# First layer-norm chunk normalised on ScalarE, and the attention V projection moved to the head-output PSUM bank

A Trainium2 kernel in raw Bass, reviewed for correctness before it was run.

## The reference

~~~python
import numpy as np
import jax
import jax.numpy as jnp
def _softmax(x, axis=-1):
    return jax.nn.softmax(x, axis=axis)
def _gelu(x):
    return jax.nn.gelu(x, approximate=True)
def _silu(x):
    return jax.nn.silu(x)
def _sigmoid(x):
    return jax.nn.sigmoid(x)
def _layernorm(x, axis=-1, eps=1e-05):
    m = jnp.mean(x, axis=axis, keepdims=True)
    v = jnp.var(x, axis=axis, keepdims=True)
    return (x - m) / jnp.sqrt(v + eps)
def _scatter_add(tgt, idx, src, axis=0):
    return tgt.at[idx].add(src)
def _segment_sum(src, seg, n):
    return jax.ops.segment_sum(src, seg, n)
kernel_name = 'mk_macaron_d1_jaxref_r8_b32a26'
def setup_inputs(seed: int=0):
    np.random.seed(seed)
    _w = jnp.asarray
    def _L0_attn_setup():
        import jax, jax.numpy as jnp
        import numpy as np
        D_MODEL = 256
        N_HEADS = 16
        HEAD_DIM = D_MODEL // N_HEADS
        ROPE_THETA = 10000.0
        BATCH = 2
        SEQ_LEN = 256
        def _apply_rope(x):
            S = x.shape[2]
            inv_freq = 1.0 / ROPE_THETA ** (jnp.arange(0, HEAD_DIM, 2, dtype=jnp.float32) / HEAD_DIM)
            t = jnp.arange(S, dtype=jnp.float32)
            freqs = jnp.outer(t, inv_freq)
            cos = jnp.cos(freqs)
            sin = jnp.sin(freqs)
            x1 = x[..., 0::2]
            x2 = x[..., 1::2]
            rot = jnp.stack([x1 * cos - x2 * sin, x1 * sin + x2 * cos], axis=-1)
            return rot.reshape(x.shape)
        key = jax.random.key(seed)
        ks = jax.random.split(key, 5)
        scale = 1.0 / np.sqrt(D_MODEL)
        x = jax.random.normal(ks[0], (BATCH, SEQ_LEN, D_MODEL), dtype=jnp.float32)
        Wq = jax.random.normal(ks[1], (D_MODEL, D_MODEL), dtype=jnp.float32) * scale
        Wk = jax.random.normal(ks[2], (D_MODEL, D_MODEL), dtype=jnp.float32) * scale
        Wv = jax.random.normal(ks[3], (D_MODEL, D_MODEL), dtype=jnp.float32) * scale
        Wo = jax.random.normal(ks[4], (D_MODEL, D_MODEL), dtype=jnp.float32) * scale
        return {'x': x, 'Wq': Wq, 'Wk': Wk, 'Wv': Wv, 'Wo': Wo}
    _L0_attn_in = _L0_attn_setup()
    def _L0_ffn_setup():
        import jax, jax.numpy as jnp
        import numpy as np
        EPS = 1e-08
        def _bit_quant(w):
            scale = jnp.maximum(jnp.mean(jnp.abs(w)), EPS)
            w_ternary = jnp.clip(jnp.round(w / scale), -1.0, 1.0)
            return w + jax.lax.stop_gradient(w_ternary - w)
        key = jax.random.key(seed)
        k = jax.random.split(key, 5)
        emb, dff = (256, 1024)
        B, S = (4, 256)
        x = jax.random.normal(k[0], (B, S, emb), dtype=jnp.float32)
        w1 = jax.random.normal(k[1], (dff, emb), dtype=jnp.float32) * 0.02
        b1 = jax.random.normal(k[2], (dff,), dtype=jnp.float32) * 0.02
        w2 = jax.random.normal(k[3], (emb, dff), dtype=jnp.float32) * 0.02
        b2 = jax.random.normal(k[4], (emb,), dtype=jnp.float32) * 0.02
        return {'x': x, 'w1': w1, 'b1': b1, 'w2': w2, 'b2': b2}
    _L0_ffn_in = _L0_ffn_setup()
    _d = {'L0_attn_x': _L0_attn_in['x'], 'L0_attn_Wq': _L0_attn_in['Wq'], 'L0_attn_Wk': _L0_attn_in['Wk'], 'L0_attn_Wv': _L0_attn_in['Wv'], 'L0_attn_Wo': _L0_attn_in['Wo'], 'L0_ffn_w1': _L0_ffn_in['w1'], 'L0_ffn_b1': _L0_ffn_in['b1'], 'L0_ffn_w2': _L0_ffn_in['w2'], 'L0_ffn_b2': _L0_ffn_in['b2']}
    _x0 = _d['L0_attn_x']
    _d['L0_attn_x'] = jax.random.normal(jax.random.fold_in(jax.random.key(seed), 1), (16, 256, 256), dtype=_x0.dtype)
    del _x0
    return _d
def reference(L0_attn_x, L0_attn_Wq, L0_attn_Wk, L0_attn_Wv, L0_attn_Wo, L0_ffn_w1, L0_ffn_b1, L0_ffn_w2, L0_ffn_b2):
    def _L0_attn_ref(x, Wq, Wk, Wv, Wo):
        import jax, jax.numpy as jnp
        import numpy as np
        D_MODEL = 256
        N_HEADS = 16
        HEAD_DIM = D_MODEL // N_HEADS
        ROPE_THETA = 10000.0
        BATCH = 2
        SEQ_LEN = 256
        def _apply_rope(x):
            S = x.shape[2]
            inv_freq = 1.0 / ROPE_THETA ** (jnp.arange(0, HEAD_DIM, 2, dtype=jnp.float32) / HEAD_DIM)
            t = jnp.arange(S, dtype=jnp.float32)
            freqs = jnp.outer(t, inv_freq)
            cos = jnp.cos(freqs)
            sin = jnp.sin(freqs)
            x1 = x[..., 0::2]
            x2 = x[..., 1::2]
            rot = jnp.stack([x1 * cos - x2 * sin, x1 * sin + x2 * cos], axis=-1)
            return rot.reshape(x.shape)
        B, S, _ = x.shape
        q = (x @ Wq.T).reshape(B, S, N_HEADS, HEAD_DIM).transpose(0, 2, 1, 3)
        k = (x @ Wk.T).reshape(B, S, N_HEADS, HEAD_DIM).transpose(0, 2, 1, 3)
        v = (x @ Wv.T).reshape(B, S, N_HEADS, HEAD_DIM).transpose(0, 2, 1, 3)
        q = _apply_rope(q)
        k = _apply_rope(k)
        scores = jnp.einsum('bhqd,bhkd->bhqk', q, k) / np.sqrt(HEAD_DIM).astype(np.float32)
        causal = jnp.tril(jnp.ones((S, S), dtype=bool))
        scores = jnp.where(causal, scores, -jnp.inf)
        attn = jax.nn.softmax(scores, axis=-1)
        out = jnp.einsum('bhqk,bhkd->bhqd', attn, v)
        out = out.transpose(0, 2, 1, 3).reshape(B, S, N_HEADS * HEAD_DIM)
        return out @ Wo.T
    def _L0_ffn_ref(x, w1, b1, w2, b2):
        import jax, jax.numpy as jnp
        import numpy as np
        EPS = 1e-08
        def _bit_quant(w):
            scale = jnp.maximum(jnp.mean(jnp.abs(w)), EPS)
            w_ternary = jnp.clip(jnp.round(w / scale), -1.0, 1.0)
            return w + jax.lax.stop_gradient(w_ternary - w)
        w1q = _bit_quant(w1)
        w2q = _bit_quant(w2)
        h = jnp.einsum('bsd,fd->bsf', x, w1q) + b1
        h = jax.nn.gelu(h, approximate=False)
        return jnp.einsum('bsf,df->bsd', h, w2q) + b2
    x = L0_attn_x
    x = x + 0.5 * _L0_ffn_ref(_layernorm(x, axis=-1), L0_ffn_w1, L0_ffn_b1, L0_ffn_w2, L0_ffn_b2)
    x = x + _L0_attn_ref(_layernorm(x, axis=-1), L0_attn_Wq, L0_attn_Wk, L0_attn_Wv, L0_attn_Wo)
    x = x + 0.5 * _L0_ffn_ref(_layernorm(x, axis=-1), L0_ffn_w1, L0_ffn_b1, L0_ffn_w2, L0_ffn_b2)
    return x
_drawn_inputs = setup_inputs
def setup_inputs(seed=0):
    import zlib
    import numpy as np
    out = dict(_drawn_inputs(seed))
    spreads = {}
    factors = {'L0_attn_Wq': 8.0,
     'L0_attn_Wk': 8.0,
     'L0_attn_Wv': 8.0,
     'L0_attn_Wo': 8.0,
     'L0_ffn_b1': 8.0,
     'L0_ffn_b2': 200.0}
    for name, (base, spread) in spreads.items():
        noise = np.random.default_rng([zlib.crc32(name.encode()), seed]).standard_normal(out[name].shape)
        drawn = base * np.exp(spread * noise) if base else spread * noise
        out[name] = jnp.asarray(drawn.astype(out[name].dtype))
    for name, factor in factors.items():
        out[name] = (out[name] * factor).astype(out[name].dtype)
    return out
~~~

## The kernel before

This version passed the check below.

Parts that the change does not touch are left out, as marked.

~~~python
import concourse.bass as bass
from concourse import mybir
from collections import namedtuple
from contextlib import ExitStack
import numpy as np
F32 = mybir.dt.float32
F32R = mybir.dt.float32r
BF16 = mybir.dt.bfloat16
ALU = mybir.AluOpType
ACT = mybir.ActivationFunctionType
AX = mybir.AxisListType
P = 128
BATCH, SEQ, D, F, HEADS = 16, 256, 256, 1024, 16
HD = D // HEADS
KC = D // P
FC = F // P
AHEAD, BEGUN = 7, 4
TILES = BATCH * SEQ // P
CT = 4
CHUNKS = TILES // CT
LAST = CHUNKS - 1
CN = CT * P
QT = SEQ // P
GROUPS = HEADS // 4
BY_ACT = (0, 2, 4, 7)
BY_DVE = (1, 3, 5, 6)
MORE_BY_ACT = FC - len(BY_ACT)
LN_EPS = 1e-5
QUANT_EPS = 1e-8
MASKED = -1e30
PARTS = 3
SLOTS = 6
HALF_ARRAY = 64
HALVES = P // HALF_ARRAY
FENCE = SEQ // HALF_ARRAY - 1
SPLIT = SLOTS * HD
SCORED = FENCE + SPLIT
ROWS = SCORED + PARTS
def macaron_kernel(nc, x, w1t, b1, w2t, b2, wqk, wv, wo, rope_cos, rope_sin, out):
    ctx = ExitStack()
    with ctx:
        def sb(name, shape, dt=F32):
            return ctx.enter_context(nc.sbuf_tensor(name, shape, dt))
        def bank(name):
            return ctx.enter_context(nc.psum_tensor(name, [P, 512], F32))
        def sem(name):
            return ctx.enter_context(nc.semaphore(name))
        banks = [bank(f"bank{i}") for i in range(8)]
        scratch = nc.dram_tensor("qk_slots", (BATCH, 2, SLOTS, 2, HD // 2, HEADS, SEQ), BF16, kind="Internal").ap()
        rden_dram = nc.dram_tensor("rden_slots", (BATCH, 2, 4 * KC * SEQ), F32, kind="Internal").ap()
        heads_dram = nc.dram_tensor("head_slots", (BATCH, 2, 4, 2 * HD, KC * SEQ), F32, kind="Internal").ap()
        res = sb("res", [P, TILES, D])
        w1q = sb("w1q", [P, KC, F], F32R)
        w2q = sb("w2q", [P, FC, D], F32R)
# ... lines 55 to 60 left out
        sin_t = sb("sin_t", [P, 2, SEQ])
        ident = sb("ident", [P, P])
        ident_b = sb("ident_b", [P, P], BF16)
        mask_qk = sb("mask_qk", [P, P], BF16)
        mask_kq = sb("mask_kq", [P, P], BF16)
        ones_mean = sb("ones_mean", [P, P])
        att_t = [sb(f"att_t{n}", [P, KC, SEQ], F32R) for n in ("_hi", "_lo")]
        pad_cols = sb("pad_cols", [P, HD])
        stats = sb("stats", [P, CT, 6])
        both = sb("both", [P, CT, 2])
        apart = sb("apart", [P, CT])
        variance = sb("variance", [P, CT])
        mean = sb("mean", [P, CT])
        minus_half = sb("minus_half", [P, CT])
        rstd = sb("rstd", [P, CT])
        xn = sb("xn", [P, CT, D])
        xt_hi, xt_lo = sb("xt_hi", [P, KC, CN], F32R), sb("xt_lo", [P, KC, CN], F32R)
        wsum = sb("wsum", [P, 32])
        wsum2 = sb("wsum2", [P, 4])
        wtot = sb("wtot", [P, 2])
        thr = sb("thr", [P, 2, 2])
        w1_in, w2_in = [sem(f"w1_in{k}") for k in range(KC)], sem("w2_in")
        bias_in, attw_in, x_in = sem("bias_in"), sem("attw_in"), sem("x_in")
        const_ready, b2_ready = sem("const_ready"), sem("b2_ready")
        attw_hi, attw_lo = sem("attw_hi"), sem("attw_lo")
        s_fold, s_fold2, s_tot, s_mean, s_thr, s_low1, s_low, s_quant = (sem(n) for n in (
            "w1_fold", "w2_fold", "w_tot", "w_mean", "w_thr", "w1_low", "w2_low", "w_quant"))
        ln_stat, ln_mom, ln_rstd, xn_ready = (sem(n) for n in (
            "ln_stat", "ln_mom", "ln_rstd", "xn_ready"))
        xt_ps, xt_hi_s, xt_lo_s = sem("xt_ps"), sem("xt_hi_s"), sem("xt_lo_s")
        h_ready, g_ready, ghi_s, ghi_act, glo_s = sem("h_ready"), sem("g_ready"), sem("ghi_s"), sem("ghi_act"), sem("glo_s")
        y_ready, y_done, xb_ready = sem("y_ready"), sem("y_done"), sem("xb_ready")
        out_s, wo_done = sem("out_s"), sem("att_wo_done")
        by_cos, by_sin, rot, rest = (sb(n, [P, 2, 2 * SEQ]) for n in ("by_cos", "by_sin", "rot", "rest"))
        few = by_cos[0:PARTS, 0, :].bitcast(BF16)
        fence_q, fence_k, minus_rows = (few[:, i * SEQ:(i + 1) * SEQ] for i in range(3))
        rows_in = [sem(f"att_rows_in{p}") for p in range(2)]
        parts = [sb("parts0", [P, 2, PARTS, 2 * SEQ], BF16)]
        den, rden = (sb(n, [P, 2, KC * SEQ * 4 // P]) for n in ("den", "rden"))
        o_sb, att, rden_rows = (sb(n, [P, KC * SEQ]) for n in ("o_sb", "att", "rden_rows"))
        turning = Turning(scratch, by_cos, by_sin, rot, rest, parts,
                          *(sem("qkv_" + n) for n in ("qk_ready", "rope", "rot", "top", "rest", "mid", "low")),
                          [[sem(f"qkv_{t}_stored{p}") for t in "qk"] for p in range(2)])
        def normaliser(pool, step, done, n, tiles):
            t = slice(0, tiles)
            mean_e, mean_o = stats[:, t, 1], stats[:, t, 4]
            pool.tensor_tensor(both[:, t, :], stats[:, t, 1:3], stats[:, t, 4:6], ALU.add).then_inc(step, 1)
            pool.tensor_tensor(apart[:, t], mean_e, mean_o, ALU.subtract).then_inc(step, 1)
            pool.wait_ge(step, 5 * n + 2)
            pool.tensor_tensor(apart[:, t], apart[:, t], apart[:, t], ALU.mult).then_inc(step, 1)
            pool.tensor_scalar(variance[:, t], both[:, t, 1], 4.0 / D, 4.0 * LN_EPS, ALU.mult, ALU.add).then_inc(step, 1)
            pool.tensor_scalar(mean[:, t], both[:, t, 0], 0.5, None, ALU.mult)
            pool.wait_ge(step, 5 * n + 4)
            pool.tensor_tensor(variance[:, t], variance[:, t], apart[:, t], ALU.add).then_inc(step, 1)
            pool.wait_ge(step, 5 * n + 5)
            pool.tensor_tensor(rstd[:, t], variance[:, t], minus_half[:, t], ALU.pow).then_inc(done, 1)
            pool.wait_ge(done, 2 * n + 1)
            pool.tensor_tensor(rstd[:, t], rstd[:, t], rstd[:, t], ALU.add).then_inc(done, 1)
        def moments(pool, n):
            pool.wait_ge(ln_stat, CT * n + CT)
            normaliser(pool, ln_mom, ln_rstd, n, CT)
        def ln_stats(c):
            for t in range(CT):
                nc.vector.bn_stats(stats[:, t, :], res[:, CT * c + t, :]).then_inc(ln_stat, 1)
        def ln_apply(dve, c, n):
            dve.wait_ge(ln_rstd, 2 * n + 2)
            for t in range(CT):
                nc.vector.tensor_scalar(xn[:, t, :], res[:, CT * c + t, :], mean[:, t:t + 1], rstd[:, t:t + 1],
                                        ALU.subtract, ALU.mult).then_inc(xn_ready, 1)
        def transpose_x(pe, n):
            pe.wait_ge(xn_ready, CT * n + CT)
            pe.wait_ge(xt_lo_s, KC * n)
            for k in range(KC):
# ... lines 134 to 140 left out
        def split_xt(dve, n, hi=xt_hi, lo=xt_lo):
            for k in range(KC):
                dve.wait_ge(xt_hi_s, KC * n + k + 1)
                nc.vector.tensor_tensor(lo[:, k, :], banks[k][:], hi[:, k, :].bitcast(F32), ALU.subtract)\
                  .then_inc(xt_lo_s, 1)
        def hidden(c, f, to, x=(xt_hi, xt_lo)):
            for i, (k, part) in enumerate((k, part) for part in x for k in range(KC)):
                last = nc.tensor.matmul(to[:], w1q[:, k, f * P:(f + 1) * P], part[:, k, :], start=i == 0, stop=i == 2 * KC - 1)
# ... lines 149 to 180 left out
        def feed_forward(phase):
# ... lines 182 to 185 left out
            with ExitStack() as stack:
                def sb(name, shape, dt=F32):
                    return stack.enter_context(nc.sbuf_tensor(name, shape, dt))
# ... lines 189 to 197 left out
                else:
                    g_lo = sb("g_lo1", [P, FC, CN], F32R)
                    sb("not_used1", [P, 10 * F // 4 - 64, 4])
                    g, g_hi = sb("g1", [P, FC, CN]), sb("g_hi1", [P, FC, CN], F32R)
                def gelu(act, gc, f, of):
                    act.wait_ge(h_ready, FC * gc + f + 1)
                    nc.scalar.activation(g[:, f, :], of[:], ACT.Gelu, bias=b1c[:, f:f + 1]).then_inc(g_ready, 1)
                def cast_by_act(act, gc, f):
                    act.wait_ge(g_ready, 4 + FC * gc + f + 1)
# ... lines 207 to 220 left out
                def threshold(m):
                    nc.vector.wait_ge(s_mean, m + 1)
                    nc.vector.tensor_scalar(thr[:, m, 0:1], y_bank[m][:, 0:1], QUANT_EPS, 0.5, ALU.max, ALU.mult).then_inc(s_thr, 1)
                    nc.vector.wait_ge(s_thr, 2 * m + 1)
                    nc.vector.tensor_scalar(thr[:, m, 1:2], thr[:, m, 0:1], -1.0, None, ALU.mult).then_inc(s_thr, 1)
                def sync(sp):
                    if phase == 0:
                        def load_x(c):
                            sp.dma_start(res[:, bass.ts(c, CT), :], x[bass.ts(c, CN), :].rearrange("(t p) d -> p t d", p=P))\
                              .then_inc(x_in, 16)
                        load_x(0)
# ... lines 232 to 245 left out
                            load_x(c)
                        sp.wait_ge(attw_in, 80)
                    else:
                        with sp.Fori(0, LAST) as c:
                            sp.wait_ge(y_done, CT * (base + c) + CT + 2)
                            sp.dma_start(out[bass.ts(c, CN), :].rearrange("(t p) d -> p t d", p=P), res[:, bass.ts(c, CT), :])\
                              .then_inc(out_s, 16)
                        for t in range(CT * LAST, CT * CHUNKS):
                            sp.wait_ge(y_done, CT * base + t + 1 + 2)
                            sp.dma_start(out[t * P:(t + 1) * P, :], res[:, t, :]).then_inc(out_s, 16)
                        sp.wait_ge(out_s, 16 * (LAST + CT))
                def gpsimd(pool):
                    if phase == 0:
                        constants(pool)
                        moments(pool, 0)
                        pool.wait_ge(bias_in, 32)
                        pool.tensor_scalar(b2h[:], b2f[:], 0.5, None, ALU.mult).then_inc(b2_ready, 1)
                        pool.wait_ge(b2_ready, 1)
                        pool.wait_ge(s_quant, 1)
                    def residual(c):
                        pool.wait_ge(xn_ready, CT * (norm + c) + CT)
                        pool.tensor_tensor(res[:, bass.ts(c, CT), :], res[:, bass.ts(c, CT), :],
                                           b2h[:].unsqueeze(1).broadcast_to([P, CT, D]), ALU.add).then_inc(xb_ready, 1)
                    residual(0)
                    if phase == 0:
                        moments(pool, 1)
                        residual(1)
                        for n, (hi, lo, full, _) in enumerate(att_weights):
                            pool.wait_ge(attw_hi, n + 1)
                            pool.tensor_tensor(lo[:], full[:], hi[:].bitcast(F32), ALU.subtract).then_inc(attw_lo, 1)
                        pool.wait_ge(attw_lo, len(att_weights))
# ... lines 277 to 279 left out
                    if phase == 0:
                        moments(pool, CHUNKS)
                        for t in range(2):
                            pool.wait_ge(turning.rope_s, t + 1)
                            pool.tensor_tensor(rot[:, t, :], by_cos[:, t, :], by_sin[:, t, :], ALU.add).then_inc(turning.rot_s, 1)
                        for t in range(2):
                            pool.wait_ge(turning.mid_s, t + 1)
                            pool.tensor_tensor(parts[0][:, t, 2, :], rest[:, t, :], parts[0][:, t, 1, :], ALU.subtract)\
                                .then_inc(turning.low_s, 1)
                def vector(dve, of_last=None):
                    if phase == 0:
                        dve.sem_inc(y_done, 2)
                        dve.wait_ge(x_in, 16)
                        ln_stats(0)
                        for k in range(KC):
                            dve.wait_ge(w1_in[k], 16)
                            nc.vector.tensor_reduce(wsum[:, 16 * k:16 * k + 16], w1f[:, k, :].rearrange("p (a b) -> p a b", b=64),
                                                    AX.X, ALU.add, apply_absolute_value=True).then_inc(s_fold, 1)
                        dve.wait_ge(s_fold, 2)
                        nc.vector.tensor_reduce(wtot[:, 0:1], wsum[:], AX.X, ALU.add).then_inc(s_tot, 1)
                        ln_apply(dve, 0, 0)
                        threshold(0)
                        for half in range(2):
                            f = slice(half * F // 2, (half + 1) * F // 2)
                            if half == 0:
                                dve.wait_ge(s_thr, 2)
                            nc.vector.tensor_scalar(w1q[:, :, f], w1f[:, :, f], thr[:, 0, 1:2], None, ALU.is_lt).then_inc(s_low1, 1)
                            dve.wait_ge(s_low1, half + 1)
                            nc.vector.scalar_tensor_tensor(w1q[:, :, f], w1f[:, :, f], thr[:, 0, 0:1], w1q[:, :, f].bitcast(F32),
                                                           ALU.is_gt, ALU.subtract).then_inc(s_quant, 1)
                            if half == 0:
                                split_xt(dve, 0)
                        dve.wait_ge(s_fold2, 4)
                        nc.vector.tensor_reduce(wtot[:, 1:2], wsum2[:], AX.X, ALU.add).then_inc(s_tot, 1)
                        threshold(1)
                    def ternary_w2(k):
                        piece = slice(k * 512, (k + 1) * 512)
                        if k == 0:
                            dve.wait_ge(s_thr, 4)
                        nc.vector.tensor_scalar(tern[1][:, piece], raw[1][:, piece], thr[:, 1, 1:2], None, ALU.is_lt).then_inc(s_low, 1)
                        dve.wait_ge(s_low, k + 1)
                        nc.vector.scalar_tensor_tensor(tern[1][:, piece], raw[1][:, piece], thr[:, 1, 0:1],
                                                       tern[1][:, piece].bitcast(F32), ALU.is_gt, ALU.subtract)\
                          .then_inc(s_quant, 1)
                    def turn_first():
                        for rows in rows_in:
                            dve.wait_ge(rows, 48)
                        for t in range(2):
                            dve.wait_ge(turning.qk_ready, t + 1)
                            rope_products(nc, turning, banks[t], t, cos_t, sin_t).then_inc(turning.rope_s, 1)
                        for t in range(2):
                            dve.wait_ge(turning.top_s, t + 1)
                            nc.vector.tensor_tensor(rest[:, t, :], rot[:, t, :], parts[0][:, t, 0, :], ALU.subtract)\
                                .then_inc(turning.rest_s, 1)
                    def chunk(c, following, ahead, begun=0):
# ... lines 335 to 338 left out
                        late = phase == 1 and isinstance(c, int) and c < 3
                        y = y_bank + h_bank if closing else y_bank + y_bank
                        if closing:
                            ln_apply(dve, following, n)
# ... lines 343 to 365 left out
                        for t in range(CT):
# ... lines 367 to 378 left out
                            nc.vector.scalar_tensor_tensor(res[:, CT * c + t, :], y[t][:, 0:D], 0.5,
                                                           res[:, CT * c + t, :], ALU.mult, ALU.add).then_inc(y_done, 1)
                    if phase == 0:
                        dve.wait_ge(x_in, 32)
# ... lines 383 to 388 left out
                    else:
# ... lines 390 to 392 left out
                        with dve.Fori(3, LAST - 1) as c:
                            chunk(c, c + 1, c + 2)
                        chunk(LAST - 1, LAST, None)
                        chunk(LAST, None, None)
                    dve.wait_ge(y_done, CT * (base + CHUNKS) + 2)
                def scalar(act, of_last=None):
                    if phase == 0:
# ... lines 400 to 403 left out
                        act.dma_start(b2f[:], b2.partition_broadcast(P)).then_inc(bias_in, 16)
                    def chunk(c, more, to=xt_hi, begun=0):
                        gc = c + base
                        first = phase == 0 and isinstance(c, int) and c == 0
                        closing = phase == 0 and isinstance(c, int) and c == LAST
                        of = from_zero if begun else in_turn
                        for f in range(begun, FC):
                            gelu(act, gc, f, of[f])
                            if first and f > 0 or f - 1 in BY_ACT and f > begun:
                                cast_by_act(act, gc, f - 1)
                            if closing and f == FC // 2 - 1:
                                round_xt(act, c + norm + 1)
                        if first or FC - 1 in BY_ACT:
                            cast_by_act(act, gc, FC - 1)
                        if closing:
                            for t in range(2):
                                act.wait_ge(turning.rot_s, t + 1)
                                nc.scalar.copy(parts[0][:, t, 0, :], rot[:, t, :]).then_inc(turning.top_s, 1)
                            for t in range(2):
                                act.wait_ge(turning.rest_s, t + 1)
                                nc.scalar.copy(parts[0][:, t, 1, :], rest[:, t, :]).then_inc(turning.mid_s, 1)
                        elif more:
                            if phase == 1 and isinstance(c, int) and c < 3:
                                of_last.copy_att(act, c)
                            round_xt(act, c + norm + 1, to)
                    if phase == 0:
                        round_xt(act, 0)
                        act.wait_ge(w2_in, 32)
                        for k in range(4):
                            nc.scalar.activation(g[:, k, :], raw[1][:, k * 512:(k + 1) * 512], ACT.Abs,
                                                 accum_out=wsum2[:, k:k + 1]).then_inc(s_fold2, 1)
                        act.wait_ge(bias_in, 32)
                        act.wait_ge(s_fold2, 4)
                    if phase == 0:
                        chunk(0, True)
                        act.wait_ge(attw_in, 80)
                        for hi, _, full, _ in att_weights:
                            nc.scalar.copy(hi[:], full[:]).then_inc(attw_hi, 1)
                        with act.Fori(1, LAST - 1) as c:
                            chunk(c, True)
                        chunk(LAST - 1, True, last_hi)
                    else:
                        chunk(0, True, begun=BEGUN)
                        chunk(1, True)
# ... lines 448 to 450 left out
                    chunk(LAST, phase == 0)
                def tensor(pe, of_last=None):
                    def mean_of(m):
                        pe.wait_ge(s_tot, m + 1)
# ... lines 455 to 462 left out
                    def chunk(c, more):
# ... lines 464 to 466 left out
                        opening = phase == 1 and isinstance(c, int) and c == 0
                        into = from_zero if opening else in_turn
                        closing = phase == 0 and isinstance(c, int) and c == LAST
                        pe.wait_ge(xt_hi_s, KC * n + KC)
                        pe.wait_ge(xt_lo_s, KC * n + KC)
                        for f in range(FC):
# ... lines 473 to 480 left out
                            if phase == 1 and not opening and f == 3:
                                pe.wait_ge(wo_done, BATCH - 2 + c if isinstance(c, int) and c < 3 else BATCH + 1)
                            if opening:
                                pe.wait_ge(g_ready, 4 + FC * gc + f - 4)
# ... lines 485 to 564 left out
Q_RUNS = ((0, 0, 2), (2, 0, 3), (5, 0, 1))
K_RUNS = ((0, 0, 3), (3, 0, 1), (4, 0, 2))
STORES = 16 * len(Q_RUNS)
LOADS = 16 * 2
UNITS = 3 * GROUPS
HALF = HEADS // 2
FIRST, LOOPED, AFTER = -2, (4, 3), 17
PASSES = tuple((w, a, k) for w, a in ((0, 0), (0, 1), (1, 0)) for k in range(KC))
class Period:
    def __init__(self, p, par=None, pairs=None):
        self.p, self.known = p, pairs is None
        self.par = p % 2 if self.known else par
# ... lines 577 to 599 left out
Turning = namedtuple("Turning", "scratch by_cos by_sin rot rest parts qk_ready rope_s rot_s top_s rest_s mid_s low_s stored")
def qk_products(nc, to, t, w, x):
    for e in range(2):
        for n, (i, a, k) in enumerate(PASSES):
# ... lines 604 to 618 left out
def attention(nc, sem, banks, turning, res, wqk, wv, wo, cos_t, sin_t, ident, ident_b, mask_qk, mask_kq, att_t, o_sb, att, rden_rows, den, rden, rden_dram, heads_dram, rows_in, minus_rows,
# ... lines 620 to 633 left out
    with ExitStack() as ctx:
        def sb(name, shape, dt=F32):
            return ctx.enter_context(nc.sbuf_tensor(name, shape, dt))
# ... lines 637 to 657 left out
        def normed_heads(dve, p):
            dve.wait_ge(heads_in, 16 * (p.p - 2))
            dve.wait_ge(rden_in, 16 * (p.p - 2))
            nc.vector.tensor_tensor(att[:], att[:], rden_rows[:], ALU.mult).then_inc(normed, 1)
        def copy_att(act, p):
            act.wait_ge(normed, p.p - 2)
            nc.scalar.copy(att_t[0][:].rearrange("p k s -> p (k s)"), att[:]).then_inc(att_hi_s, 1)
        def low_att(dve, p):
            dve.wait_ge(att_hi_s, p.p - 2)
            nc.vector.tensor_tensor(att_t[1][:].rearrange("p k s -> p (k s)"), att[:],
                                    att_t[0][:].rearrange("p k s -> p (k s)").bitcast(F32), ALU.subtract).then_inc(att_lo_s, 1)
        def output(pe, p, to=mixed[1]):
            pe.wait_ge(att_lo_s, p.p - 2)
            if to is o_bank:
                pe.wait_ge(o_copied, 2 * BATCH)
            elif p.has(3):
                pe.wait_ge(v_done, p.p + 4)
            else:
                pe.wait_ge(wo_done, p.p - 2)
            for t in range(QT):
                for n, (w, a, k) in enumerate(PASSES):
                    last = nc.tensor.matmul(to[:, t * D:(t + 1) * D], att_t[a][:, k, t * P:(t + 1) * P], wo[w][:, k, :],
                                            start=n == 0, stop=n == len(PASSES) - 1)
            last.then_inc(wo_ready, 1)
        def add_output(dve, p, of=mixed[1]):
            b = p.p - 3
            dve.wait_ge(wo_ready, b + 1)
            nc.vector.tensor_tensor(res[:, bass.ts(b, QT), :], of[:].rearrange("p (t d) -> p t d", t=QT),
                                    res[:, bass.ts(b, QT), :], ALU.add).then_inc(wo_done, 1)
        def sync(sp):
            def load(p, h):
                b, par = p.p + 2, p.parity(2)
# ... lines 690 to 706 left out
            def store_heads(p, h):
                sp.wait_ge(o_copied, 2 * p.p + h)
                sp.dma_start(heads_dram[p.p - 1 + h, 1 - h].rearrange("j r s -> (j r) s"), o_sb[:]).then_inc(o_stored, 16)
            def load_den(p):
# ... lines 711 to 749 left out
        def gpsimd(pool):
            def pad(p):
                b, par = p.p + 1, p.parity(1)
                pool.wait_ge(v_done, b + 1)
                if p.has(-1):
                    pool.wait_ge(pv_done, 2 * p.p)
# ... lines 756 to 769 left out
            def rotate(p, t):
                b = p.p + 3
                pool.wait_ge(rope_s, 2 * b + t + 1)
                if p.has(2):
                    pool.wait_ge(rest_s, 2 * (b - 1) + t + 1)
# ... lines 775 to 813 left out
        def vector(dve, then):
# ... lines 815 to 828 left out
            def statistics(pair):
                for t in range(CT):
                    nc.vector.bn_stats(stats[:, t, :], res[:, CT * pair + t, :]).then_inc(stat_s, 1)
            def normalise(p):
                b, par = p.p + 4, p.parity(4)
# ... lines 834 to 836 left out
                for t in range(QT):
                    n = QT * par + t
                    nc.vector.tensor_scalar(xn[:, n, :], res[:, QT * b + t, :], mean[:, n:n + 1], rstd[:, n:n + 1],
                                            ALU.subtract, ALU.mult).then_inc(xn_s, 1)
            def rope(p):
                b = p.p + 3
                for t in range(2):
                    dve.wait_ge(qk_ready, 2 * b + t + 1)
                    if p.has(2):
                        dve.wait_ge(rot_s, 2 * (b - 1) + t + 1)
                    rope_products(nc, turning, mixed[t], t, cos_t, sin_t).then_inc(rope_s, 1)
            def take_rest(p, t):
                b, par = p.p + 3, p.parity(3)
# ... lines 850 to 908 left out
        def scalar(act, then):
            def copy_heads(p, h):
                act.wait_ge(pv_done, 2 * p.p + h)
                if p.has(-1):
                    act.wait_ge(o_stored, 16 * (2 * p.p + h - 1))
                nc.scalar.copy(o_sb[:], o_bank[:]).then_inc(o_copied, 1)
            def exponentials(p, h):
                for n in range(6 * h, 6 * h + 6):
                    g, u = n // 3, n % 3
                    if n == 6 * h and (p.has(-1) or h):
                        act.wait_ge(pv_done, 2 * p.p + h)
                    act.wait_ge(t_ready, UNITS * p.p + n + 1)
                    nc.scalar.activation(probs[g % 2][:, 512 * u:512 * u + 512], t_ring[n % 2][:], ACT.Exp, scale=0.25)\
                      .then_inc(t_done, 1)
            def top(p, t):
                b, par = p.p + 3, p.parity(3)
                act.wait_ge(rot_s, 2 * b + t + 1)
                if p.has(1):
                    act.wait_ge(stored[par][t], STORES * p.turn(3))
                nc.scalar.copy(parts[par][:, t, 0, :], rot[:, t, :]).then_inc(top_s, 1)
            def middle(p, t):
                b, par = p.p + 3, p.parity(3)
                act.wait_ge(rest_s, 2 * b + t + 1)
                nc.scalar.copy(parts[par][:, t, 1, :], rest[:, t, :]).then_inc(mid_s, 1)
            def copy_v(p, of=mixed[1]):
                b = p.p + 3
                act.wait_ge(v_ready, b + 1)
                nc.scalar.copy(v_all[:, bass.ts(b, QT), :].rearrange("p t d -> p (t d)"), of[:]).then_inc(v_done, 1)
            def copy_xt(p):
                act.wait_ge(xt_ps, p.p + 3)
                nc.scalar.copy(xt[p.parity(4)][0], mixed[0][:].rearrange("p (k n) -> p k n", k=KC)).then_inc(xt_hi_s, 1)
            def copy_max(p, h):
                act.wait_ge(mt_ps, 2 * (p.p + 1) + h + 1)
                if p.has(-1):
                    act.wait_ge(m_loaded[p.parity(1)][h], 16 * p.turn(1))
                if p.has(0):
                    act.wait_ge(m_loaded[p.parity(0)][h], 16 * (p.turn(0) + 1))
                nc.scalar.copy(mt[h][:], mt_bank[0:PARTS * HALF, 0:SEQ // 2].bitcast(BF16)).then_inc(mt_sb, 1)
            def step(p, h):
                last = p.known and p.p == BATCH
                if last and h == 0:
                    for f in (2, 3):
                        then.gelu(act, CHUNKS, f, banks[f])
                    then.cast_by_act(act, CHUNKS, 2)
                if p.has(-1) if h == 0 else p.has(0):
                    copy_heads(p, h)
                if p.has(0):
# ... lines 956 to 958 left out
                if h == 1:
                    if p.has(3):
                        top(p, 0)
                        top(p, 1)
                        copy_v(p)
                        middle(p, 0)
                    if p.has(4, 2):
# ... lines 966 to 980 left out
        def tensor(pe):
            def fence(to, mask):
                for c in range(HALVES):
                    c = bass.ts(c, HALF_ARRAY)
                    nc.tensor.matmul(to[c, :, c], ident_b[:, c], mask[:, c].unsqueeze(1).broadcast_to([P, to.shape[1], HALF_ARRAY]), start=True, stop=False, skip_group_check=True)
            def halves(to, weights, moving, stop):
                for c in range(HALVES):
                    c = bass.ts(c, HALF_ARRAY)
                    last = nc.tensor.matmul(to[c, :], weights[:, c], moving, start=False, stop=stop, skip_group_check=True)
                return last
            def S(p, n):
# ... lines 992 to 1002 left out
                if u == 0:
                    fence(r[:].rearrange("p (a k) -> p a k", a=4), mask_qk)
                    for j in range(4):
                        h = 4 * g + j
                        last = halves(r[:, j * P:(j + 1) * P], q[0:SCORED, h, 0:P], k[0:SCORED, h, 0:P], j == 3)
                else:
                    fence(r[:].rearrange("p (a k) -> p a k", a=2)[:, :, P:SEQ], mask_qk)
                    for j in range(2):
# ... lines 1011 to 1013 left out
            def T(p, n):
# ... lines 1015 to 1020 left out
                if u < 2:
                    fence(r[:].rearrange("p (a q) -> p a q", a=2)[:, :, 0:P], mask_kq)
                    for j in range(2):
                        h = 4 * g + 2 * u + j
                        last = halves(r[:, j * SEQ:(j + 1) * SEQ], k[0:ROWS, h, 0:P], q[0:ROWS, h, :], j == 1)
                else:
                    fence(r[:].rearrange("p (a q) -> p a q", a=4), mask_kq)
                    for j in range(4):
                        h = 4 * g + j
                        last = halves(r[:, j * P:(j + 1) * P], k[0:ROWS, h, P:SEQ], q[0:ROWS, h, P:SEQ], j == 3)
                last.then_inc(t_ready, 1)
            def PV(p, h):
                par = p.par
                pe.wait_ge(t_done, UNITS * p.p + 6 * h + 6)
                if h == 0:
                    pe.wait_ge(vp_ready, p.p + 1)
                if p.has(-1) or h:
                    pe.wait_ge(o_copied, 2 * p.p + h)
                for g in range(2):
                    o = o_bank[:, g * SEQ:(g + 1) * SEQ]
                    for j in range(4):
                        nc.tensor.matmul(o[32 * j:32 * j + 32, :], v_pad[par][:, 0, HALF * h + 4 * g + j, :],
                                         probs[g][:, j * SEQ:(j + 1) * SEQ], start=True, stop=False, skip_group_check=True)
                    for j in range(4):
                        last = nc.tensor.matmul(o[32 * j:32 * j + 32, P:SEQ], v_pad[par][:, 1, HALF * h + 4 * g + j, :],
                                                probs[g][:, 4 * SEQ + j * P:4 * SEQ + (j + 1) * P], start=False, stop=True,
                                                skip_group_check=True)
                last.then_inc(pv_done, 1)
            def MT(p, h):
                pe.wait_ge(max_s, 4 * (2 * (p.p + 1) + h) + 4)
                for t in range(QT):
                    last = nc.tensor.transpose(mt_bank[:, t * P // 2:(t + 1) * P // 2].bitcast(BF16),
                                               m_parts[:, t, :, :].rearrange("p a h -> p (a h)"), ident_b[:])
                last.then_inc(mt_ps, 1)
            def QK(p):
                b, par = p.p + 3, p.parity(3)
                for t in range(2):
                    if t == 0 and p.has(3, 2):
                        pe.wait_ge(xt_lo_s, b - 1)
                    if t == 1 and p.has(-4):
                        pe.wait_ge(wo_done, p.p - 2)
                    elif t == 1 and p.has(2, 1):
                        pe.wait_ge(v_done, b)
                    qk_products(nc, mixed[t], t, wqk, xt[par]).then_inc(qk_ready, 1)
            def V(p, to=mixed[1]):
                b, par = p.p + 3, p.parity(3)
                pe.wait_ge(rope_s, 2 * b + 2)
                for t in range(QT):
                    for n, (w, a, k) in enumerate(PASSES):
                        last = nc.tensor.matmul(to[:, t * D:(t + 1) * D], xt[par][a][:, k, t * P:(t + 1) * P], wv[w][:, k, :],
                                                start=n == 0, stop=n == len(PASSES) - 1)
                last.then_inc(v_ready, 1)
            def XT(p):
                b, par = p.p + 4, p.parity(4)
                pe.wait_ge(xn_s, QT * (b - 1))
                pe.wait_ge(rope_s, 2 * (b - 1) + 1)
                for k in range(KC):
                    for t in range(QT):
                        last = nc.tensor.transpose(mixed[0][:, k * SEQ + t * P:k * SEQ + (t + 1) * P],
                                                   xn[:, QT * par + t, k * P:(k + 1) * P], ident[:])
                last.then_inc(xt_ps, 1)
            def step(p, h):
# ... lines 1083 to 1091 left out
                if h == 0:
# ... lines 1093 to 1097 left out
                    if last:
                        hidden_ahead(pe, 4)
                    if p.known and p.p == FIRST:
                        V(Period(FIRST - 1), t_ring[1])
                        pe.wait_ge(y_done, CT * CHUNKS)
                    if p.has(3):
                        QK(p)
                else:
                    if p.has(3):
                        V(p)
# ... lines 1108 to 1130 left out
def kernel(**inputs):
# ... lines 1132 to 1152 left out
    args = [nc.dram_tensor(n, a.shape, mybir.dt.from_np(a.dtype), kind="ExternalInput").ap() for n, a in arrays.items()]
    out = nc.dram_tensor("out", (BATCH * SEQ, D), F32, kind="ExternalOutput").ap()
# ... lines 1155 to 1158 left out
~~~

## The change

The start of the kernel is shortened by applying the first chunk's layer norm on ScalarE as one `Identity` activation with `scale=rstd` and `bias=-mean*rstd`. GpSimd prepares the bias in a new tile `shift`, so VectorE can go straight on to the weight thresholds. In attention, the V projection leaves `mixed[1]` and uses `o_bank` in the gap between the two halves of the head outputs. The output projection then waits only for the rotary products that read `mixed[1]`, no longer for the copy of V.

~~~diff
--- before.py
+++ after.py
@@ -72,8 +72,9 @@
         variance = sb("variance", [P, CT])
         mean = sb("mean", [P, CT])
         minus_half = sb("minus_half", [P, CT])
         rstd = sb("rstd", [P, CT])
+        shift = sb("shift", [P, CT])
         xn = sb("xn", [P, CT, D])
         xt_hi, xt_lo = sb("xt_hi", [P, KC, CN], F32R), sb("xt_lo", [P, KC, CN], F32R)
         wsum = sb("wsum", [P, 32])
         wsum2 = sb("wsum2", [P, 4])
@@ -86,8 +87,9 @@
         s_fold, s_fold2, s_tot, s_mean, s_thr, s_low1, s_low, s_quant = (sem(n) for n in (
             "w1_fold", "w2_fold", "w_tot", "w_mean", "w_thr", "w1_low", "w2_low", "w_quant"))
         ln_stat, ln_mom, ln_rstd, xn_ready = (sem(n) for n in (
             "ln_stat", "ln_mom", "ln_rstd", "xn_ready"))
+        x0_shift = sem("x0_shift")
         xt_ps, xt_hi_s, xt_lo_s = sem("xt_ps"), sem("xt_hi_s"), sem("xt_lo_s")
         h_ready, g_ready, ghi_s, ghi_act, glo_s = sem("h_ready"), sem("g_ready"), sem("ghi_s"), sem("ghi_act"), sem("glo_s")
         y_ready, y_done, xb_ready = sem("y_ready"), sem("y_done"), sem("xb_ready")
         out_s, wo_done = sem("out_s"), sem("att_wo_done")
@@ -257,8 +259,12 @@
                 def gpsimd(pool):
                     if phase == 0:
                         constants(pool)
                         moments(pool, 0)
+                        pool.tensor_scalar(shift[:], both[:, :, 0], -0.5, None, ALU.mult).then_inc(x0_shift, 1)
+                        pool.wait_ge(x0_shift, 1)
+                        pool.wait_ge(ln_rstd, 2)
+                        pool.tensor_tensor(shift[:], shift[:], rstd[:], ALU.mult).then_inc(x0_shift, 1)
                         pool.wait_ge(bias_in, 32)
                         pool.tensor_scalar(b2h[:], b2f[:], 0.5, None, ALU.mult).then_inc(b2_ready, 1)
                         pool.wait_ge(b2_ready, 1)
                         pool.wait_ge(s_quant, 1)
@@ -296,9 +302,8 @@
                             nc.vector.tensor_reduce(wsum[:, 16 * k:16 * k + 16], w1f[:, k, :].rearrange("p (a b) -> p a b", b=64),
                                                     AX.X, ALU.add, apply_absolute_value=True).then_inc(s_fold, 1)
                         dve.wait_ge(s_fold, 2)
                         nc.vector.tensor_reduce(wtot[:, 0:1], wsum[:], AX.X, ALU.add).then_inc(s_tot, 1)
-                        ln_apply(dve, 0, 0)
                         threshold(0)
                         for half in range(2):
                             f = slice(half * F // 2, (half + 1) * F // 2)
                             if half == 0:
@@ -426,8 +431,12 @@
                             if phase == 1 and isinstance(c, int) and c < 3:
                                 of_last.copy_att(act, c)
                             round_xt(act, c + norm + 1, to)
                     if phase == 0:
+                        act.wait_ge(x0_shift, 2)
+                        for t in range(CT):
+                            nc.scalar.activation(xn[:, t, :], res[:, t, :], ACT.Identity, bias=shift[:, t:t + 1],
+                                                 scale=rstd[:, t:t + 1]).then_inc(xn_ready, 1)
                         round_xt(act, 0)
                         act.wait_ge(w2_in, 32)
                         for k in range(4):
                             nc.scalar.activation(g[:, k, :], raw[1][:, k * 512:(k + 1) * 512], ACT.Abs,
@@ -670,9 +679,9 @@
             pe.wait_ge(att_lo_s, p.p - 2)
             if to is o_bank:
                 pe.wait_ge(o_copied, 2 * BATCH)
             elif p.has(3):
-                pe.wait_ge(v_done, p.p + 4)
+                pe.wait_ge(rope_s, 2 * (p.p + 3) + 2)
             else:
                 pe.wait_ge(wo_done, p.p - 2)
             for t in range(QT):
                 for n, (w, a, k) in enumerate(PASSES):
@@ -929,9 +938,9 @@
             def middle(p, t):
                 b, par = p.p + 3, p.parity(3)
                 act.wait_ge(rest_s, 2 * b + t + 1)
                 nc.scalar.copy(parts[par][:, t, 1, :], rest[:, t, :]).then_inc(mid_s, 1)
-            def copy_v(p, of=mixed[1]):
+            def copy_v(p, of=o_bank):
                 b = p.p + 3
                 act.wait_ge(v_ready, b + 1)
                 nc.scalar.copy(v_all[:, bass.ts(b, QT), :].rearrange("p t d -> p (t d)"), of[:]).then_inc(v_done, 1)
             def copy_xt(p):
@@ -1035,8 +1044,12 @@
                 if h == 0:
                     pe.wait_ge(vp_ready, p.p + 1)
                 if p.has(-1) or h:
                     pe.wait_ge(o_copied, 2 * p.p + h)
+                else:
+                    pe.wait_ge(v_done, 3)
+                if h and p.has(3):
+                    pe.wait_ge(v_done, p.p + 4)
                 for g in range(2):
                     o = o_bank[:, g * SEQ:(g + 1) * SEQ]
                     for j in range(4):
                         nc.tensor.matmul(o[32 * j:32 * j + 32, :], v_pad[par][:, 0, HALF * h + 4 * g + j, :],
@@ -1059,13 +1072,18 @@
                         pe.wait_ge(xt_lo_s, b - 1)
                     if t == 1 and p.has(-4):
                         pe.wait_ge(wo_done, p.p - 2)
                     elif t == 1 and p.has(2, 1):
-                        pe.wait_ge(v_done, b)
+                        pe.wait_ge(rope_s, 2 * b)
                     qk_products(nc, mixed[t], t, wqk, xt[par]).then_inc(qk_ready, 1)
-            def V(p, to=mixed[1]):
+            def V(p, to=o_bank):
                 b, par = p.p + 3, p.parity(3)
-                pe.wait_ge(rope_s, 2 * b + 2)
+                if p.has(0):
+                    pe.wait_ge(o_copied, 2 * p.p + 1)
+                elif p.p >= FIRST:
+                    pe.wait_ge(v_done, b)
+                else:
+                    pe.wait_ge(rope_s, 2 * b + 2)
                 for t in range(QT):
                     for n, (w, a, k) in enumerate(PASSES):
                         last = nc.tensor.matmul(to[:, t * D:(t + 1) * D], xt[par][a][:, k, t * P:(t + 1) * P], wv[w][:, k, :],
                                                 start=n == 0, stop=n == len(PASSES) - 1)
~~~

## The check

The check is the build for the chip, then a run in the instruction-level simulator with its race detector on. The run must end, and the outputs must be finite and agree with the reference within bounds. The ways it can end:

A. it passes
B. a data race: two accesses to the same memory (SBUF, PSUM or DRAM) that nothing orders, a PSUM bank conflict among them
C. a semaphore race: a wait that different increments can meet, or an increment or clear that is not ordered with a wait and can change what the wait sees
D. deadlock or hang: instructions wait on each other for ever, whether the build finds the cycle, the simulator stops, or the run times out
E. NaN or inf turns up in an output or on the way
F. wrong values: finite, but they differ from the reference by more than the check allows
G. a read of memory that was never written or still holds another tile's data, or an access out of bounds
H. the build refuses the kernel: no space, an operand or instruction that the hardware rules do not allow, or a check of the builder such as low-precision accumulation
I. the chip stops the program with an error

## The review, before the run

**`shift`, `rstd`, `both` (first chunk).** GpSimd writes `shift` twice, with `pool.wait_ge(x0_shift, 1)` and `pool.wait_ge(ln_rstd, 2)` between. `both` is already covered by the step waits in `normaliser`. ScalarE waits for `x0_shift` 2, which comes after the second `rstd` write. `-0.5*both[...,0]*rstd` is `-mean*rstd`, so the result is the same up to fp32 rounding. GpSimd next writes `rstd` and `both` in `moments(pool, 1)`, after `residual(0)` has waited for `xn_ready` 4. All four activations are then finished. That wait also guards the update of `res`.

**Order lost on VectorE.** `ln_apply(dve, 0, 0)` held VectorE until `ln_rstd` 2, which protected `stats` from `ln_stats(1)`. The replacement chain runs `x0_shift`, ScalarE, `xn_ready`, PE transposes, `xt_ps`, `round_xt`, `xt_hi_s`, `split_xt(dve, 0)`. That call precedes `dve.wait_ge(x_in, 32)`. The same chain orders the two writers of `xn`, and the increments of `xn_ready` (ScalarE 1 to 4, VectorE from 5). The load of `res` reaches ScalarE through `x_in`, `ln_stat` and `x0_shift`.

**`o_bank`, steady state.** `copy_heads(p, 1)` brings `o_copied` to 2p+1, and `V(p)` waits for exactly that. `copy_v(p)` brings `v_done` to p+4, and `PV(p, 1)` waits for that under `h and p.has(3)`. `PV(p+1, 0)` waits for `o_copied` 2p+2. With p=5 the order is PV(5,0), copy (11), V of batch 8, copy (`v_done` 9), PV(5,1), copy (12).

**`o_bank`, edges.**
- V(-3) still uses `t_ring[1]` and keeps its `rope_s` 2 wait.
- V(-2) waits for `v_done` 1, which also frees `t_ring[1]` for T.
- V(-1) waits for `v_done` 2.
- PV(0,0) takes the new `else` and waits for `v_done` 3.
- From p=13 there is no V, and the old waits suffice.

**V(-2) against the feed-forward tail.** It no longer waits for `rope_s` 4, and `y_done` 32 (offset 2) leaves the last two tiles possibly unread. These sit in `h_bank[0:2]` through `y_bank + h_bank`. The phase-1 guard on `wo_done` at `f == 3` points to `o_bank` being the fourth hidden bank. Its last reader is then a GELU that PE has already waited behind. The bank table is not shown, so this is an inference. Later writes to the other banks follow `XT(-2)`, which waits for `xn_s` and `rope_s` from VectorE after the tail.

**`mixed[1]`.** The cycle is now QK, rope, output, `add_output`, next QK. `output(p)` waits for `rope_s` 2(p+3)+2, both products of that batch. QK waits for `wo_done` p-2 from p=4, and for `rope_s` 2b before that, where no output exists yet. `output(13)` falls to the `wo_done` branch as before.

**`xt`.** V drops its rope wait, but QK of the same batch read the same tiles earlier on PE. `copy_xt` overwrites that parity only after a later `XT` on PE.

**Deadlock.** `PV(p, 1)` now waits for `copy_v(p)`, which follows `exponentials(p, 1)` and both `top` calls on ScalarE, and perhaps `copy_max(p, 1)`. The exponentials need T units that must precede PV, and `top` needs QK, rope and rotate of the same period. If `copy_max(p, 1)` stood ahead of `copy_v(p)` on ScalarE and `MT(p, 1)` after `PV(p, 1)` on PE, a cycle would close. Such an order is unlikely. The new waits also need PV(p,0), V(p), PV(p,1) in that PE order.

**PSUM bits and groups.** Each V group starts with `start=True` on its own columns and finishes before the next. Full groups already follow PV in this bank through `output(..., to=o_bank)`. PV starts afresh in every quadrant.

**Build.** `Identity` with per-partition scale and bias is legal per the Trainium skill's "ScalarE: Activation LUTs". `shift` costs 16 bytes per partition, and one semaphore is added.

Least trust: the new `v_done` wait in `PV(p, 1)`, set against the unseen order in PE's `step`, followed by V(-2)'s first use of `o_bank`.

Chances: A 78%, B 8%, C 2%, D 6%, E 0.5%, F 1.5%, G 1%, H 2.5%, I 0.5%.

Forecast: A

## The result

The version passed the check. It also gave the right result on a Trainium2 chip.

## Which parts matter

Each of these was run through the same check:

- the change without its part at lines 430 to 674 (from `round_xt(act, 0)`) of the kernel before: deadlocked ("DeadlockException: Deadlock detected! / simulate(): machine quiescent with 39 timeline(s) still parked — deadlock: /   core 0 I-1494: parked on SemWait { wait: SyncWait { sync_type: semaphore, id: 124, ant_name: Some("xt_hi_s"), wait_mode: sem_ge_imm, wait_value: Some(1), wait_reg: None }, receive_overhead_ns: 7 }")
- the change without its part at lines 1039 to 1067 (from `for g in range(2):`) of the kernel before: failed with a data race ("PsumBankConflict: PSUM bank conflict (core 0): PE WRITE(bank5) and the earlier Activation READ(bank5) both use PSUM bank 5, partitions 0-31, and nothing orders them: the earlier instruction is Activation instruction #167 and engine PE is only synchronized with Activation instructions through #164. Two engines may not access one 2048-byte PSUM bank within the same 32-partition quadrant at the same time, reads included and whether or not their bytes overlap (here partitions 0-127 on Activation and 0-31 on PE): the bank is one single-ported RAM per partitio")

## Why

The pass rests on two hand-overs: the first normalised chunk and the new tenant of `o_bank`.

**First chunk.** `ln_apply(dve, 0, 0)` is gone, so the four `nc.scalar.activation(xn[:, t, :], ...)` calls alone bring `xn_ready` from 0 to 4. ScalarE first waits `act.wait_ge(x0_shift, 2)`. The second increment comes from the multiply by `rstd`, which follows `pool.wait_ge(ln_rstd, 2)`, so both `shift` and the doubled `rstd` are final. The bias is -0.5·`both`·`rstd`, which is -mean·rstd. GpSimd cannot reuse `rstd` early, because `residual(0)` waits for `xn_ready` 4 before `moments(pool, 1)`.

The run without the part at lines 430 to 674 shows that the new producer is required. VectorE reaches `split_xt(dve, 0)` after `threshold(0)`. Its first wait there is for `xt_hi_s` 1, the value in the message; PE's wait in `chunk` is for 2. What feeds that count should stand earlier on ScalarE: the four activations before `round_xt(act, 0)`. With them absent, `transpose_x` on PE waits for `xn_ready` 4 for ever and nothing downstream starts. This is a missing producer, not an order cycle. That run also restored the old wait in `output`, but it stopped too early to say anything about it.

**`o_bank`.** The counts interleave. `copy_heads(p, 1)` raises `o_copied` to 2p+1. `V(p)` waits for that, `copy_v(p)` raises `v_done` to p+4, and `PV(p, 1)` waits for p+4. `copy_heads(p+1, 0)` raises `o_copied` to 2p+2, and `PV(p+1, 0)` waits for that. At the start V(-3) uses `t_ring[1]`. V(-2) and V(-1) wait for `v_done` 1 and 2, and PV(0,0) waits for 3 through the new `else`.

The run without the part at lines 1039 to 1067 put back the old V (into `mixed[1]`), the old QK wait, and PV without the `v_done` waits. `copy_v` still read `o_bank`. The detector reported a PE write to bank5, partitions 0-31, against an earlier ScalarE read of partitions 0-127. PV's outputs `o[32 * j:32 * j + 32, :]` have that width at j = 0, and `copy_v` reads the whole bank. So the likely pair is PV after `copy_v`, with `o_bank` as bank5; the bank's assignment is in lines left out. If so, PE's remaining waits did not cover that copy.

**`mixed[1]`.** With V gone, its readers in the lines shown are the rope products and `add_output`. `output` waits for `rope_s` 2(p+3)+2, both products of that batch. QK waits for `wo_done` once outputs exist and, where `p.has(2, 1)` holds, for `rope_s` 2b before that. A `rope_s` count one lower in `output` would not by itself hold PE until the second product, the one that reads `mixed[1]`, is done (not run).

**Not settled.** The second run removed PV's two waits, QK's new wait, V's new bank and V's three-way gate together, so it does not say which was needed. The order of MT, V and PV inside PE's `step` is in lines left out. The full run ending shows no cycle there. It also shows no race between V(-2) and the feed-forward tail, though which semaphore chain closes that one is inferred.

## On a chip

The simulator's race detector judges by the synchronisation between engines, while by the Trainium skill's "PSUM — Partial Sum Buffer" the chip does not arbitrate a bank conflict but raises an error and may return wrong data. The chip run shown gave the right result, so nothing in the ordering or the `Identity` path spoiled that run; nothing shown gives the time gained.

## The review in hindsight

The forecast was right. The step that decided it was counting `o_copied` 2p+1, `v_done` p+4 and `o_copied` 2p+2 as one chain through V, `copy_v` and both PV halves. Working the start by hand (V(-2), V(-1), and PV(0,0) through the new `else`) completed it.

The second run bears on PV's `v_done` waits but not on the doubt the review named, which was PE's unseen order: with those waits gone, together with V's new bank and the new waits of V and QK, a conflict between PE and ScalarE on one bank appeared. The first run bears out the `xn_ready` chain as written, since without the activations the wait in `split_xt` never ended.

Two points stayed inferences: that V(-2) follows the last GELU reader of that bank, and that MT does not stand after PV(p,1) on PE. The review called the first an inference and the opposite of the second unlikely. The full run met neither a race nor a deadlock, without showing how. No flaw in the chain of `o_bank` counts shows up.

## What to carry to other kernels

When a PSUM bank gains a second tenant, write the whole cycle of writers and readers with semaphore values, including the first trips where the steady-state wait does not apply. In the run that took out the new waits of PV, V and QK and put V back in its old bank, a PE write conflicted with an earlier ScalarE read in one bank, although PE was synchronized with ScalarE instructions before that read. When a producer moves to another engine, check that exactly one engine still makes the early increments: with the ScalarE activations left out, the kernel deadlocked on a count that nothing raised.
